# A change to a kernel

A Trainium2 kernel in raw Bass. Each change is traced through the code before it is run; then its result is given, and at the end why.

## The inputs

From the reference program:

~~~python
kernel_name = 'mk_flamingo_gated_d4_seqx_r8_f4e1b5'
~~~

The reference program's inputs, by name, type and shape:

~~~text
x: float32 [128, 64, 128]
ctx_1024: float32 [128, 64, 128]
mask_1x1xSxS2_ik0: int32 [1, 1, 64, 64]
mask_BxS2_bf0: bool [128, 64]
g_xattn: float32 [4]
g_ffn: float32 [4]
L0_ffn_in_proj_w: float32 [384, 128]
L0_ffn_in_proj_b: float32 [384]
L0_ffn_out_proj_w: float32 [128, 128]
L0_ffn_out_proj_b: float32 [128]
L0_ffn_ln1_g: float32 [128]
L0_ffn_ln1_b: float32 [128]
L0_ffn_ln2_g: float32 [128]
L0_ffn_ln2_b: float32 [128]
L0_ffn_wg: float32 [128, 8]
L0_ffn_w1: float32 [8, 128, 512]
L0_ffn_b1: float32 [8, 512]
L0_ffn_w2: float32 [8, 512, 128]
L0_ffn_b2: float32 [8, 128]
L1_xattn_w_sim: float32 [384]
L1_xattn_b_sim: float32 [1]
L1_xattn_W_qv: float32 [512, 128]
L1_xattn_b_qv: float32 [128]
L1_ffn_Wg: float32 [16, 128]
L1_ffn_W1: float32 [16, 128, 128]
L1_ffn_b1: float32 [16, 128]
L1_ffn_W2: float32 [16, 128, 128]
L1_ffn_b2: float32 [16, 128]
L1_ffn_W3: float32 [16, 128, 128]
L1_ffn_b3: float32 [16, 128]
L2_xattn_w_q: float32 [128, 128]
L2_xattn_b_q: float32 [128]
L2_xattn_w_k: float32 [128, 128]
L2_xattn_b_k: float32 [128]
L2_xattn_w_v: float32 [128, 128]
L2_xattn_b_v: float32 [128]
L2_xattn_w_o: float32 [128, 128]
L2_xattn_b_o: float32 [128]
L2_ffn_gamma: float32 [128]
L2_ffn_beta: float32 [128]
L2_ffn_router_w: float32 [8, 128]
L2_ffn_W1: float32 [8, 128, 512]
L2_ffn_W2: float32 [8, 512, 128]
L3_xattn_Wq: float32 [128, 128]
L3_xattn_bq: float32 [128]
L3_xattn_Wk: float32 [128, 128]
L3_xattn_bk: float32 [128]
L3_xattn_Wv: float32 [128, 128]
L3_xattn_bv: float32 [128]
L3_xattn_Wo: float32 [128, 128]
L3_xattn_bo: float32 [128]
L3_xattn_ln1_g: float32 [128]
L3_xattn_ln1_b: float32 [128]
L3_xattn_W1: float32 [128, 512]
L3_xattn_b1: float32 [512]
L3_xattn_W2: float32 [512, 128]
L3_xattn_b2: float32 [128]
L3_xattn_ln2_g: float32 [128]
L3_xattn_ln2_b: float32 [128]
L3_ffn_Wq: float32 [128, 128]
L3_ffn_routers: float32 [255, 128]
L3_ffn_leaf_keys: float32 [256, 128]
L3_ffn_leaf_values: float32 [256, 128]
L3_ffn_Wout_w: float32 [128, 128]
L3_ffn_Wout_b: float32 [128]
~~~

## The kernel

This version passes the check below. Parts that the changes do not touch are left out, as marked.

~~~python
from contextlib import ExitStack
import numpy as np
import concourse.bass as bass
from concourse import mybir
F32 = mybir.dt.float32
F32R = mybir.dt.float32r
U8 = mybir.dt.uint8
I32 = mybir.dt.int32
ALU = mybir.AluOpType
ACT = mybir.ActivationFunctionType
AX = mybir.AxisListType
P = 128
B, S, D = 128, 64, 128
TOKENS = B * S
TILES = TOKENS // P
G = 4
GROUPS = TILES // G
N = G * P
# ... lines 19 to 27 left out
L2_E, L2_H, L2_TEMP = 8, 512, 1.5
FFN = 512
LEAVES = 256
BIG = 3.4028234e38
def reuse(eng, sem, value):
    if not (isinstance(value, int) and value <= 0):
        eng.wait_ge(sem, value)
# ... lines 35 to 76 left out
        self.bank = [ctx.enter_context(nc.psum_tensor(f"bank{k}", [P, 512], F32)) for k in range(8)]
# ... lines 78 to 88 left out
    def sem(self, what):
        self.sems.append(self.nc.alloc_semaphore(f"{self.name}_{what}"))
        return self.sems[-1]
    def sb(self, what, shape, dt=F32):
        return self.ctx.enter_context(self.nc.sbuf_tensor(f"{self.name}_{what}", shape, dt))
class Ahead:
    def __init__(self, chip, ctx, name, **shapes):
        self.dram, self.names = chip.dram, [f"{name}_{what}" for what in shapes]
        self.tensors = [ctx.enter_context(chip.nc.sbuf_tensor(f"{name}_{what}_ahead", shape, F32))
                        for what, shape in shapes.items()]
        self.loaded = ctx.enter_context(chip.nc.semaphore(f"{name}_weights_ahead"))
    def start(self, sp):
        for tensor, name in zip(self.tensors, self.names):
            sp.dma_start(tensor[(slice(None),) * len(tensor.shape)], self.dram[name]).then_inc(self.loaded, DMA)
    def wait(self, eng):
        eng.wait_ge(self.loaded, len(self.tensors) * DMA)
class LayerNorm:
# ... lines 106 to 127 left out
    def vector_apply(self, v, i, tile, out, done):
        v.wait_ge(self.rstd_done, i + 1)
        for t in range(G):
            v.tensor_scalar(out[:, t, :], tile(t), self.mv[:, t, 0:1], self.rstd[:, t:t + 1],
                            ALU.subtract, ALU.mult).then_inc(done, 1)
def split_product(pe, out, high_low, moving):
    w_high, w_low = high_low
    m_high, m_low = moving
    pe.matmul(out, w_high, m_high, start=True, stop=False)
    pe.matmul(out, w_high, m_low, start=False, stop=False)
    return pe.matmul(out, w_low, m_high, start=False, stop=True)
# ... lines 139 to 165 left out
def l0_mix(chip):
    nc, dram, x_all, bank = chip.nc, chip.dram, chip.x_all, chip.bank
    with Phase(chip, "l0mix") as ph:
# ... lines 169 to 183 left out
        with nc.Block() as block:
# ... lines 185 to 193 left out
            def _(act):
# ... lines 195 to 202 left out
                for h in range(2):
                    act.wait_ge(stored[h], loads(GROUPS - 2 + h, h))
# ... lines 205 to 233 left out
def l0_attention(chip, y1_all, logits, ahead):
    nc, dram, x_all, bank, ident = chip.nc, chip.dram, chip.x_all, chip.bank, chip.ident
    H, HD0 = L0_HEADS, L0_HD
    scale = HD0 ** -0.5
    with Phase(chip, "l0att") as ph:
# ... lines 239 to 243 left out
        z, z_t = ph.sb("z", [P, 2, G, D]), ph.sb("z_t", [P, 2, N])
# ... lines 245 to 253 left out
        z_done, z_turned, z_t_done = ph.sem("z"), ph.sem("z_turned"), ph.sem("z_t")
# ... lines 255 to 276 left out
        with nc.Block() as block:
# ... lines 278 to 324 left out
            def _(pe):
# ... lines 326 to 330 left out
                def make_qk(i, h):
                    reuse(pe, v_out, i)
                    pe.wait_ge(z_t_done, i + 1)
                    pe.matmul(bank[6][:, :], wqkv[:, D:2 * D], z_t[:, h], start=True, stop=True).then_inc(k_made, 1)
                    pe.matmul(bank[7][:, :], wqkv[:, 0:D], z_t[:, h], start=True, stop=True).then_inc(q_made, 1)
# ... lines 336 to 396 left out
            def _(act):
                act.wait_ge(w_in, 9 * DMA)
                act.wait_ge(consts_done, 2)
                def z_out(i, h):
                    act.wait_ge(z_turned, i + 1)
                    act.activation(z_t[:, h], bank[6][:, :], ACT.Identity).then_inc(z_t_done, 1)
                def q_part(i, h):
                    act.wait_ge(q_made, i + 1)
                    act.activation(q_t[:, h], bank[7][:, :], ACT.Identity, bias=bq_scaled[:, 0:1], scale=scale)\
                        .then_inc(q_out, 1)
                def k_parts(i, h):
                    act.wait_ge(k_made, i + 1)
                    reuse(act, scored, (i - 1) * G)
                    for n in range(H):
                        act.activation(k_heads[:, h, :, n, :], bank[6][:, :].rearrange("p (t m) -> p t m", t=G),
                                       ACT.Identity, bias=k_bias[:, n:n + 1], scale=of_head[:, n:n + 1]).then_inc(k_out, 1)
# ... lines 413 to 418 left out
                def turned(i, t):
                    act.wait_ge(p_turned, i * G + t + 1)
                    reuse(act, o_made, i * G + t - 1)
                    act.activation(probs_t[:, t % 2].rearrange("p n q -> p (n q)"), bank[2][:, :], ACT.Identity)\
                        .then_inc(p_t_done, 1)
                def o_out(i, h):
                    act.wait_ge(o_made, i * G + G)
                    reuse(act, proj_done, i - 1)
                    act.activation(o_t[:, h], bank[4][:, :], ACT.Identity).then_inc(o_t_done, 1)
                def y1_out(i, h):
                    act.wait_ge(y1_turned, i + 1)
                    reuse(act, stored[h], loads(i - 2, h))
                    act.activation(y1_t[:, h], bank[3][:, :], ACT.Identity).then_inc(y1_t_done, 1)
                def store(i, h):
                    act.wait_ge(y1_t_done, i + 1)
                    act.dma_start(y1_t_dram[:, bass.ds(i, 1), :].rearrange("p a n -> p (a n)"), y1_t[:, h])\
                        .then_inc(stored[h], DMA)
                def front(i, h, *parts):
                    for part in parts or (z_out, k_parts, q_part):
                        part(i, h)
# ... lines 439 to 448 left out
                for h in range(2):
                    act.wait_ge(stored[h], loads(GROUPS - 2 + h, h))
            @block.vector
            def _(v):
# ... lines 453 to 486 left out
                def keep_logits(i):
                    v.wait_ge(gated, i + 1)
                    v.tensor_scalar(logits[:, bass.ds(i * G, G), :],
# ... lines 490 to 513 left out
def l0_route(chip, logits, weight, ahead, w12, b12):
    nc, dram, bank = chip.nc, chip.dram, chip.bank
    E, C = L0_E, L0_FF // P
    with Phase(chip, "l0route") as ph:
        w1_t, w2 = ahead.tensors
# ... lines 519 to 530 left out
        with nc.Block() as block:
# ... lines 532 to 542 left out
            def _(act):
# ... lines 544 to 546 left out
                for half in range(2):
                    act.activation(w12[:, half * 4:half * 4 + 4, :].rearrange("p e d -> p (e d)"), bank[1 + half][:, :],
                                   ACT.Identity).then_inc(merged_out, 1)
            @block.tensor
            def _(pe):
                ahead.wait(pe)
# ... lines 553 to 566 left out
            def _(v):
# ... lines 568 to 570 left out
                v.tensor_tensor(shifted[:, :, :], logits[:, :, :], wide(best), ALU.subtract).then_inc(done, 1)
# ... lines 572 to 603 left out
def l0_experts(chip, y1_all, weight, w12, b12):
    nc, dram, x_all, bank, ident = chip.nc, chip.dram, chip.x_all, chip.bank, chip.ident
    E = L0_E
    with Phase(chip, "l0moe") as ph:
        ln = LayerNorm(ph, "ln")
        ln_g, ln_b = ph.sb("ln_g", [P, D]), ph.sb("ln_b", [P, D])
        y1_t = ph.sb("y1_t", [P, 2, N])
        w_now, w_t = ph.sb("w_now", [P, 2, G, E]), ph.sb("w_t", [E, N])
        acc, normed = ph.sb("acc", [P, 2, G, D]), ph.sb("normed", [P, 2, G, D])
        w_in, affine = ph.sem("w_in"), ph.sem("affine")
# ... lines 614 to 617 left out
        y1_t_dram = dram["y1_t"].rearrange("p (g n) -> p g n", g=GROUPS)
# ... lines 619 to 621 left out
        with nc.Block() as block:
            @block.sync
            def _(sp):
                for dst, name in ((ln_g, "l0_ln2_g"), (ln_b, "l0_ln2_b")):
                    sp.dma_start(dst[:, :], dram[name]).then_inc(w_in, DMA)
                def main(i, h, nxt):
                    def load(g):
                        reuse(sp, made, (g - 1) * 2 * G)
                        sp.dma_start(y1_t[:, h], y1_t_dram[:, bass.ds(g, 1), :].rearrange("p a n -> p (a n)"))\
# ... lines 631 to 637 left out
                for h in range(2):
                    sp.wait_ge(stored[h], loads(GROUPS - 2 + h, h))
            @block.gpsimd
            def _(pool):
                pool.wait_ge(affine, 2)
# ... lines 643 to 686 left out
            def _(act):
                def front(i, h):
                    act.wait_ge(w_turned, i + 1)
                    reuse(act, biased, i)
                    act.activation(w_t[:, :], bank[6][0:E, :], ACT.Identity).then_inc(w_t_done, 1)
                    act.wait_ge(biased, i + 1)
                    reuse(act, normed_done, (i - 1) * G)
                    act.activation(acc[:, h].rearrange("p t d -> p (t d)"), bank[7][:, :], ACT.Identity)\
# ... lines 695 to 697 left out
            def _(v):
                v.wait_ge(w_in, 2 * DMA)
                v.tensor_scalar(ln_g[:, :], ln_g[:, :], tanh_g, None, ALU.mult).then_inc(affine, 1)
                v.tensor_scalar(ln_b[:, :], ln_b[:, :], tanh_g, None, ALU.mult).then_inc(affine, 1)
                def take_weights(i, h):
                    reuse(v, w_turned, i - 1)
                    reuse(v, used, (i - 1) * G * E)
                    v.tensor_scalar(w_now[:, h], weight[:, bass.ds(i * G, G), :], 1.0, None, ALU.mult)\
# ... lines 706 to 740 left out
def l1_mix(chip, ahead):
    nc, dram, x_all, bank, ident = chip.nc, chip.dram, chip.x_all, chip.bank, chip.ident
    with Phase(chip, "l1mix") as ph:
# ... lines 744 to 746 left out
        ctx, ctx_t = ph.sb("ctx", [P, 2, G, D]), ph.sb("ctx_t", [P, 2, N])
        e, e_t = ph.sb("e", [P, 2, G, D]), ph.sb("e_t", [P, 2, N])
        e_late, e_t_late = ph.sb("e_late", [P, 2, G, D]), ph.sb("e_t_late", [P, 2, N])
        key_t = ph.sb("key_t", [P, 2, N])
        top, own = ph.sb("top", [P, G]), ph.sb("own", [P, 2, G])
        sim, rsum = ph.sb("sim", [P, G, S]), ph.sb("rsum", [P, G])
        attn, attn_t = ph.sb("attn", [P, G, 2, S]), ph.sb("attn_t", [P, N])
        peak, peak_sum = ph.sb("peak", [G, 2]), ph.sb("peak_sum", [G, 2])
        pick, pick_two = ph.sb("pick", [G, 2, 2, S]), ph.sb("pick_two", [P, G, 2])
        hq_t, ehq_t, ehc_t = ph.sb("hq_t", [P, 2, N]), ph.sb("ehq_t", [P, N]), ph.sb("ehc_t", [P, N])
        out = ph.sb("out", [P, N])
# ... lines 758 to 774 left out
        ctx_t_dram = dram["ctx_t"].rearrange("p (g n) -> p g n", g=GROUPS)
        tanh_g = chip.tanh_g[:, 1:2]
        tiles = lambda ap: ap.rearrange("p (t d) -> p t d", t=G)
        with nc.Block() as block:
            @block.sync
            def _(sp):
# ... lines 781 to 786 left out
                def load_ctx(i, h):
                    reuse(sp, hq_done, i - 1)
                    sp.dma_start(ctx[:, h], group_of(ctx_dram, i)).then_inc(ctx_in[h], DMA)
                    sp.dma_start(ctx_t[:, h], ctx_t_dram[:, bass.ds(i, 1), :].rearrange("p a n -> p (a n)"))\
# ... lines 791 to 794 left out
                def main(i, h, nxt):
                    ago(i, 0, lambda g: load_ctx(g, h))
                    ago(i, -2, lambda g: load_x(g, h))
                    if isinstance(i, int) and i == 1:
                        ahead.start(sp)
# ... lines 800 to 806 left out
            def _(pe):
# ... lines 808 to 812 left out
                def similarity(i, h):
# ... lines 814 to 817 left out
                    for t in range(G):
                        for b in range(2):
                            c = slice(t * P + b * S, t * P + (b + 1) * S)
# ... lines 821 to 853 left out
                def mix(i, h):
# ... lines 855 to 858 left out
                    for t in range(G):
                        c = slice(t * P, (t + 1) * P)
# ... lines 861 to 873 left out
            def _(act):
                def e_out(i, h):
                    act.wait_ge(e_turned, i + 1)
                    reuse(act, e_t_kept, i - 1)
                    act.activation(e_t[:, h], bank[0][:, :], ACT.Identity).then_inc(e_t_done, 1)
                def keep_e(i, h):
                    act.wait_ge(e_done, i * G + G)
                    reuse(act, hc_made, i - 1)
                    act.activation(e_late[:, h], e[:, h], ACT.Identity).then_inc(e_kept, 1)
                    act.wait_ge(e_t_done, i + 1)
                    reuse(act, mixed, i - 1)
                    act.activation(e_t_late[:, h], e_t[:, h], ACT.Identity).then_inc(e_t_kept, 1)
# ... lines 886 to 888 left out
                def attention_out(i):
                    act.wait_ge(attn_turned, i + 1)
                    act.activation(attn_t[:, :], bank[3][:, :], ACT.Identity).then_inc(attn_t_done, 1)
                def hq_part(i, h):
                    act.wait_ge(hq_done, i + 1)
                    reuse(act, mixed, i - 1)
                    act.activation(hq_t[:, h], bank[4][:, :], ACT.Identity).then_inc(hq_out, 1)
# ... lines 896 to 907 left out
            def _(v):
# ... lines 909 to 924 left out
                def rows(i, h):
# ... lines 926 to 928 left out
                    v.tensor_tensor(sim[:, :, :], scores, wide(top), ALU.subtract).then_inc(shifted, 1)
# ... lines 930 to 933 left out
                def normalize_rows(i):
# ... lines 935 to 940 left out
                    for b in range(2):
                        r = slice(b * S, (b + 1) * S)
                        v.tensor_tensor(attn[r, :, b, :], sim[r, :, :], rsum[r, :].unsqueeze(2).to_broadcast([S, G, S]),
                                        ALU.mult).then_inc(attn_done, 1)
                def shift_pick(i, h):
# ... lines 946 to 949 left out
                    v.tensor_tensor(pick[:, h], maxima, over(peak), ALU.subtract).then_inc(pick_shifted, 1)
# ... lines 951 to 998 left out
def l1_ffn(chip, ahead):
    nc, dram, x_all, bank, ident = chip.nc, chip.dram, chip.x_all, chip.bank, chip.ident
    E, EG, PER = L1_E, L1_GROUPS, L1_E // L1_GROUPS
    with Phase(chip, "l1ffn") as ph:
        ln = LayerNorm(ph, "ln")
        w1, w3, w2 = ahead.tensors
# ... lines 1005 to 1007 left out
        z, z_t = ph.sb("z", [P, G, D]), ph.sb("z_t", [P, N])
        z_high, z_low = ph.sb("z_high", [P, 2, N], F32R), ph.sb("z_low", [P, 2, N], F32R)
# ... lines 1010 to 1016 left out
        w_t = ph.sb("w_t", [E, 2, N])
        K = 4
        act1, act3, hid = ph.sb("act1", [P, K, N]), ph.sb("act3", [P, K, N]), ph.sb("hid", [P, K, N])
        bias, acc = ph.sb("bias", [P, G, D]), ph.sb("acc", [P, G, D])
        w_in, ones_set = ph.sem("w_in"), ph.sem("ones_set")
        z_done, z_turned, z_t_done = ph.sem("z"), ph.sem("z_turned"), ph.sem("z_t")
# ... lines 1023 to 1033 left out
        with nc.Block() as block:
# ... lines 1035 to 1040 left out
            def _(pool):
                pool.memset(ones[:, :], 1.0).then_inc(ones_set, 1)
                ahead.wait(pool)
# ... lines 1044 to 1051 left out
                def split_weights(i, h):
                    for e in range(0, E, 4):
                        for k, source in enumerate((w1, w3)):
                            pool.wait_ge(w_high_done, e // 2 + k + 1)
                            pool.tensor_tensor(w13_low[:, k, e:e + 4, :], source[:, e:e + 4, :],
                                               w13_high[:, k, e:e + 4, :].bitcast(F32), ALU.subtract)\
# ... lines 1058 to 1060 left out
                def front(i, h, *parts):
                    for part in parts or (rstd, split_weights, lead):
                        part(i, h)
# ... lines 1064 to 1070 left out
            def _(pe):
                pe.wait_ge(w_in, 5 * DMA)
                ahead.wait(pe)
# ... lines 1074 to 1077 left out
                def router(i, h):
                    pe.wait_ge(z_t_done, i + 1)
                    reuse(pe, bias_out, i)
                    for t in range(G):
                        for b in range(2):
                            r = slice(b * S, (b + 1) * S)
                            mm = pe.matmul(bank[7][r, t * E:(t + 1) * E], z_t[:, t * P + b * S:t * P + (b + 1) * S],
                                           wg[:, :], start=True, stop=True)
                    mm.then_inc(gated, 1)
                def weights(i, h):
# ... lines 1088 to 1092 left out
                def front(i, h, *parts):
                    for part in parts or (turn, router, weights, lead0, lead1):
                        part(i, h)
# ... lines 1096 to 1099 left out
                def hidden(i, h, e):
# ... lines 1101 to 1106 left out
                    split_product(pe, bank[1 + k][:, :], (w13_high[:, 0, e, :], w13_low[:, 0, e, :]), z_parts)\
                        .then_inc(made1, 1)
                    reuse(pe, act3_done, i * E + e - 1)
                    split_product(pe, bank[3 + k][:, :], (w13_high[:, 1, e, :], w13_low[:, 1, e, :]), z_parts)\
# ... lines 1111 to 1119 left out
                def main(i, h, nxt):
# ... lines 1121 to 1125 left out
                    for e in range(E):
# ... lines 1127 to 1131 left out
                        for at, part in ((6, turn), (8, router), (E - 1, weights)):
                            if e == at:
                                nxt(part)
                over_groups(front, main, pe)
            @block.scalar
            def _(act):
                act.wait_ge(w_in, 5 * DMA)
                ahead.wait(act)
                for e in range(0, E, 4):
                    for k, source in enumerate((w1, w3)):
                        act.activation(w13_high[:, k, e:e + 4, :], source[:, e:e + 4, :], ACT.Identity).then_inc(w_high_done, 1)
                def z_out(i, h):
                    act.wait_ge(z_turned, i + 1)
                    reuse(act, gated, i)
                    act.activation(z_t[:, :], bank[0][:, :], ACT.Identity).then_inc(z_t_done, 1)
                    act.activation(z_high[:, h], bank[0][:, :], ACT.Identity).then_inc(z_high_done, 1)
# ... lines 1148 to 1151 left out
                def weights_out(i, h):
                    act.wait_ge(w_turned, i + 1)
                    act.activation(w_t[:, h], bank[0][0:E, :], ACT.Identity).then_inc(w_t_done, 1)
                def front(i, h, *parts):
                    for part in parts or (z_out, gates, weights_out, lead):
                        part(i, h)
                def drain(i, e):
# ... lines 1159 to 1163 left out
                    act.activation(act3[:, e % K], bank[3 + e % 2][:, :], ACT.Identity, bias=b3[:, e:e + 1])\
# ... lines 1165 to 1168 left out
                def main(i, h, nxt):
                    act.wait_ge(biased, i + 1)
                    reuse(act, used, (i - 1) * E + 1)
                    act.activation(bias[:, :, :].rearrange("p t d -> p (t d)"), bank[7][:, :], ACT.Identity)\
                        .then_inc(bias_out, 1)
                    for e in range(2, E):
                        drain(i, e)
                        for at, part in ((8, z_out), (10, gates)):
                            if e == at:
                                nxt(part)
# ... lines 1179 to 1181 left out
            def _(v):
                v.wait_ge(w_in, 5 * DMA)
                ahead.wait(v)
# ... lines 1185 to 1189 left out
                def z_rest(i, h):
                    v.wait_ge(z_high_done, i + 1)
                    reuse(v, made3, (i - 1) * E)
                    v.tensor_tensor(z_low[:, h], bank[0][:, :], z_high[:, h].bitcast(F32), ALU.subtract)\
# ... lines 1194 to 1274 left out
                def front(i, h, *parts):
                    for part in parts or (stats, apply, z_rest, choose_groups, choose_experts, weigh):
                        part(i, h)
# ... lines 1278 to 1290 left out
                def main(i, h, nxt):
                    for e in range(E):
                        add_output(i, h, e)
                        for at_e, part in ((0, stats), (4, apply), (8, z_rest), (9, choose_groups), (11, choose_experts), (12, weigh)):
                            if e == at_e:
                                nxt(part)
# ... lines 1297 to 1310 left out
class Gathered:
# ... lines 1312 to 1318 left out
    def pool_slots(self, pool, i, h):
        reuse(pool, self.joined, (i - 1) * self.picks.K * G)
        pool.tensor_copy(self.slot[:, h], self.picks.slot[:, :, bass.ds(i * G, G)]).then_inc(self.slot_done, 1)
    def pool_gather(self, pool, i, h, n):
# ... lines 1323 to 1326 left out
        pool.indirect_dma_start(out=self.rows[:, h, t, k, :], out_offset=None, in_=self.picks.rows_out,
                                in_offset=bass.IndirectOffsetOnAxis(ap=self.slot[:, h, k, t:t + 1], axis=0))\
            .then_inc(self.landed[h], DMA)
    def vector(self, v, i, h):
        K = self.picks.K
        v.tensor_copy(self.share[:, :, :], self.picks.share[:, :, bass.ds(i * G, G)]).then_inc(self.share_done, 1)
# ... lines 1333 to 1351 left out
def cross_attention(chip, name, gate, masked_scores, after, joins, ahead=None):
    nc, dram, x_all, bank, ident = chip.nc, chip.dram, chip.x_all, chip.bank, chip.ident
# ... lines 1354 to 1358 left out
    with Phase(chip, name) as ph:
# ... lines 1360 to 1363 left out
        ctx_t = ph.sb("ctx_t", [P, 2, N])
        z, z_t = ph.sb("z", [P, 2, G, D]), ph.sb("z_t", [P, N])
# ... lines 1366 to 1368 left out
        rsum, o, o_t = ph.sb("rsum", [P, 2, 2 * HP, 2]), ph.sb("o", [P, G, D]), ph.sb("o_t", [P, N])
# ... lines 1370 to 1372 left out
        z_done, z_turned, z_t_done = ph.sem("z"), ph.sem("z_turned"), ph.sem("z_t")
# ... lines 1374 to 1384 left out
        ctx_t_dram = dram["ctx_t"].rearrange("p (g n) -> p g n", g=GROUPS)
        tanh_g = chip.tanh_g[:, gate:gate + 1]
        half_rows = lambda b: slice(b * S, (b + 1) * S)
        with nc.Block() as block:
            @block.sync
            def _(sp):
# ... lines 1391 to 1396 left out
                def step(i, h):
                    reuse(sp, v_made, i - 1)
                    sp.dma_start(ctx_t[:, h], ctx_t_dram[:, bass.ds(i, 1), :].rearrange("p a n -> p (a n)"))\
                        .then_inc(ctx_in[h], DMA)
                    if ahead and isinstance(i, int) and i == 1:
                        ahead.start(sp)
                each_group(step, sp)
            @block.gpsimd
            def _(pool):
# ... lines 1406 to 1413 left out
                def shift(i, u):
                    pool.wait_ge(topped, i * U + u + 1)
                    row = probs[:, u].rearrange("p (j k) -> p j k", k=S)
                    pool.tensor_tensor(row, row, top[:, u, :].unsqueeze(2).to_broadcast([P, J, S]), ALU.subtract)\
                        .then_inc(shifted, 1)
                def front(i, h, *parts):
                    for part in parts or (rstd,):
                        part(i, h)
# ... lines 1422 to 1434 left out
            def _(pe):
                pe.wait_ge(w_in, 9 * DMA)
                def halves_of(dst, w, src, done):
                    moving = src.rearrange("p (t b s) -> p t b s", t=G, b=2)
                    for b in range(2):
                        for f in range(F):
                            mm = pe.matmul(dst[half_rows(b), f * N // 2:(f + 1) * N // 2],
# ... lines 1442 to 1450 left out
                def make_q(i, h):
                    pe.wait_ge(z_t_done, i + 1)
                    halves_of(bank[6], wq, z_t[:, :], q_made)
# ... lines 1454 to 1492 left out
                def front(i, h, *parts):
                    for part in parts or (make_k, turn_z, make_q, make_v):
                        part(i, h)
# ... lines 1496 to 1514 left out
            def _(act):
# ... lines 1516 to 1518 left out
                def z_out(i, h):
                    act.wait_ge(z_turned, i + 1)
                    act.activation(z_t[:, :], bank[6][:, :], ACT.Identity).then_inc(z_t_done, 1)
                def q_parts(i, h):
                    act.wait_ge(q_made, i + 1)
                    reuse(act, scored, (i - 1) * U)
                    for b in range(2):
                        for f in range(F):
                            r = half_rows(b)
                            act.activation(q_blocks[r, h, f, :, b * S:(b + 1) * S],
                                           bank[6][r, f * N // 2:(f + 1) * N // 2].rearrange("p (t s) -> p t s", t=G),
                                           ACT.Identity, bias=q_bias[r, f:f + 1], scale=scale).then_inc(q_out, 1)
                def k_parts(i, h, which):
# ... lines 1532 to 1534 left out
                    for j, f in (divmod(n, F) for n in which):
                        act.activation(k_heads[:, h, f, :, j, :],
                                       bank[7][:, f * N // 2:(f + 1) * N // 2].rearrange("p (t s) -> p t s", t=G),
                                       ACT.Identity, bias=k_bias[:, f, j:j + 1], scale=of_head[:, j:j + 1])\
# ... lines 1539 to 1544 left out
                def turned(i, u):
                    act.wait_ge(p_turned, i * U + u + 1)
                    reuse(act, pv_done, i * U + u - 1)
                    act.activation(probs_t[:, u % 2].rearrange("p a q -> p (a q)"), bank[2 + u % 2][:, :],
                                   ACT.Identity).then_inc(p_t_done, 1)
                def front(i, h, *parts):
                    for part in parts or (*k_at, z_out, q_parts):
                        part(i, h)
                def o_out(i):
                    act.wait_ge(o_turned, i + 1)
                    act.activation(o_t[:, :], bank[5][:, :], ACT.Identity).then_inc(o_t_done, 1)
# ... lines 1556 to 1563 left out
            def _(v):
# ... lines 1565 to 1596 left out
                def front(i, h, *parts):
                    for part in parts or (stats, apply, value_rows, table):
                        part(i, h)
# ... lines 1600 to 1646 left out
class PaddingCaps:
# ... lines 1648 to 1656 left out
    def table(self, v, i, h):
        v.tensor_scalar(self.maskf[:, :], self.mask[:, bass.ds(i * G * S, G * S)], 1.0, None, ALU.min)\
# ... lines 1659 to 1694 left out
        nc, sb = chip.nc, lambda what, shape, dt=F32: ctx.enter_context(nc.sbuf_tensor(f"{name}_{what}", shape, dt))
        self.K, self.E, self.NT = picks, experts, tiles
# ... lines 1697 to 1702 left out
def l2_ffn(chip, ahead, picks):
    nc, dram, x_all, bank, ident = chip.nc, chip.dram, chip.x_all, chip.bank, chip.ident
    E, C, K, NT, STRIDE = L2_E, L2_H // P, picks.K, picks.NT, picks.stride
    T = 4 * G
    CHUNKS = TILES // T
    QUADS = NT // 4
    RING = 8
    with Phase(chip, "l2ffn") as ph:
        w1, w2 = ahead.tensors
# ... lines 1712 to 1718 left out
        z, z_t = ph.sb("z", [P, TILES, D]), ph.sb("z_t", [P, 2, N])
        best, place, shifted = ph.sb("best", [P, T]), ph.sb("place", [P, T, E]), ph.sb("shifted", [P, T, E])
        prob, hot, below = ph.sb("prob", [P, T, E]), ph.sb("hot", [P, K, T, E]), ph.sb("below", [P, T, E])
        sel, cum = ph.sb("sel", [P, E, T + 1]), ph.sb("cum", [P, E, T + 1])
        spot, taken, weight = ph.sb("spot", [P, T, E]), ph.sb("taken", [P, K, T, E]), ph.sb("weight", [P, K, T])
        rsum = ph.sb("rsum", [P, T])
        full, n_tiles, ends = ph.sb("full", [P, E, TILES]), ph.sb("n_tiles", [P, E]), ph.sb("ends", [P, E])
        past, tile_e, before = ph.sb("past", [P, NT, E]), ph.sb("tile_e", [P, NT]), ph.sb("before", [P, NT])
# ... lines 1727 to 1732 stand in the diff
        gain_done, z_done, x_done = ph.sem("gain"), ph.sem("z"), ph.sem("x")
        z_turned, z_t_done, gated = ph.sem("z_turned"), ph.sem("z_t"), ph.sem("gated")
        route, exped, placed = ph.sem("route_steps"), ph.sem("exped"), ph.sem("placed")
# ... lines 1736 to 1741 stand in the diff
        tanh_g = chip.tanh_g[:, 6:7]
        ROUTE = 23
        CONSTS = 9
        rows_out = picks.rows_out.rearrange("(q t p) d -> q p t d", t=4, p=P)
        def chunk(c):
            return slice(c * T, (c + 1) * T)
        with nc.Block() as block:
            @block.sync
            def _(sp):
# ... lines 1751 to 1759 left out
                for e in range(E):
                    r = sp.value_load(pad_row[0:1, e:e + 1], min_val=0, max_val=E * STRIDE - P)
                    sp.dma_start(picks.rows_in[bass.ds(r, P), :], zeros[:, :]).then_inc(padded, DMA)
# ... lines 1763 to 1765 left out
                def load(j):
# ... lines 1767 to 1769 left out
                    sp.dma_start(xs[:, j % RING, :], picks.rows_in[bass.ds(r, P), :]).then_inc(x_in[j % RING], DMA)
# ... lines 1771 to 1773 left out
                for q in range(QUADS + 2):
                    if q < QUADS:
# ... lines 1776 to 1779 left out
                for h in range(2):
                    sp.wait_ge(stored[h], (QUADS + 1 - h) // 2 * DMA)
            @block.gpsimd
            def _(pool):
# ... lines 1784 to 1794 left out
                def scatter(i):
                    pool.wait_ge(routed, i // 4 + 1)
                    for t in range(G):
                        for k in range(K):
                            n = i * G + t
                            pool.indirect_dma_start(
                                out=picks.rows_in,
                                out_offset=bass.IndirectOffsetOnAxis(ap=slot_in[:, k, n:n + 1], axis=0),
                                in_=z[:, n, :], in_offset=None).then_inc(scattered, DMA)
                root(0)
                for i in range(GROUPS):
                    if i + 1 < GROUPS:
# ... lines 1807 to 1809 left out
                for i in range(GROUPS - 5, GROUPS):
                    scatter(i)
            @block.tensor
            def _(pe):
# ... lines 1814 to 1819 left out
                def router(i):
# ... lines 1821 to 1823 left out
                    for t in range(G):
                        at = (i % 4 * G + t) * E
                        for b in range(2):
                            r = slice(b * S, (b + 1) * S)
                            mm = pe.matmul(bank[1 + i // 4 % 2][r, at:at + E],
                                           z_t[:, i % 2, t * P + b * S:t * P + (b + 1) * S], wr[:, :],
# ... lines 1830 to 1837 left out
                for i in range(GROUPS):
# ... lines 1839 to 1844 left out
                chosen = {}
                def turn(q):
                    for t in range(4):
                        j = q * 4 + t
                        pe.wait_ge(x_in[j % RING], (j // RING + 1) * DMA)
                    pe.wait_ge(z_t_done, GROUPS)
                    reuse(pe, turned_out, q)
# ... lines 1852 to 1863 stand in the diff
                    transposes(pe, bank[3 + j % 2], [hid[:, j % 2, c * P:(c + 1) * P] for c in range(C)], ident)\
                        .then_inc(hid_turned, 1)
                def output(j):
                    q, t = j // 4, j % 4
                    pe.wait_ge(hid_t_done, j + 1)
                    if t == 0:
                        reuse(pe, y_done, q - 1)
                    for c in range(C):
                        mm = pe.matmul(bank[5 + q % 2][:, t * D:(t + 1) * D], hid_t[:, j % 2, c * P:(c + 1) * P],
                                       w2[:, bass.ds(chosen[j], 1), c, :].rearrange("p a d -> p (a d)"),
                                       start=(c == 0), stop=(c == C - 1))
# ... lines 1875 to 1880 stand in the diff
                turn_hidden(0)
                for j in range(NT):
                    if j % 4 == 1 and j // 4 + 1 < QUADS:
                        turn(j // 4 + 1)
                    if j + 2 < NT:
                        hidden(j + 2)
                    if j + 1 < NT:
                        turn_hidden(j + 1)
                    output(j)
            @block.scalar
            def _(act):
                act.wait_ge(w_in, CONSTS * DMA)
                def affine(buffer, done):
                    act.activation(buffer, bank[0][:, :], ACT.Identity, bias=beta[:, 0:1], scale=gamma[:, 0:1])\
                        .then_inc(done, 1)
# ... lines 1896 to 1902 stand in the diff
                    if i and i % 4 == 0:
                        exps(i // 4 - 1)
                exps(CHUNKS - 1)
                def x_out(q):
                    act.wait_ge(turned, q + 1)
# ... lines 1908 to 1913 stand in the diff
                    act.activation(hid[:, j % 2], bank[1 + j % 2][:, :], ACT.Silu).then_inc(hid_done, 1)
                x_out(0)
                silu(0)
                for j in range(NT):
                    if j % 4 == 1 and j // 4 + 1 < QUADS:
                        x_out(j // 4 + 1)
                    if j + 1 < NT:
                        silu(j + 1)
            @block.vector
            def _(v):
# ... lines 1924 to 1944 left out
                def apply(i):
# ... lines 1946 to 1949 left out
                    for t in range(G):
                        v.tensor_scalar(z[:, i * G + t, :], x_all[:, i * G + t, :], mv[:, h, t, 0:1],
                                        roots[:, h, 1, t:t + 1], ALU.subtract, ALU.mult).then_inc(z_done, 1)
# ... lines 1953 to 1958 left out
                def choose(c):
# ... lines 1960 to 1969 left out
                    step(v.tensor_tensor(shifted[:, :, :], logits, wide(best), ALU.subtract))
# ... lines 1971 to 2027 left out
                def tile_list():
# ... lines 2029 to 2048 left out
                    next_step(v.tensor_tensor(before[:, :], numbers[:, :], before[:, :], ALU.subtract))
# ... lines 2050 to 2052 left out
                def output_slots():
# ... lines 2054 to 2060 left out
                    next_step(v.tensor_tensor(ends[:, :], ends[:, :], n_tiles[:, :], ALU.subtract))
                    next_step(v.scalar_tensor_tensor(out=ends[:, :], in0=ends[:, :], scalar=float(P), in1=base[:, :],
                                                     op0=ALU.mult, op1=ALU.subtract))
                    next_step(v.tensor_copy(jump[:, 0:1], ends[:, 0:1]))
                    next_step(v.tensor_tensor(jump[:, 1:E], ends[:, 1:E], ends[:, 0:E - 1], ALU.subtract))
# ... lines 2066 to 2068 left out
                                              jump[:, :].unsqueeze(1).to_broadcast([P, K * TILES, E]), ALU.mult))
                    next_step(v.tensor_reduce(moved[:, :, :].rearrange("p k t -> p (k t)"), inside[:, :, :], AX.X, ALU.add))
                    v.tensor_tensor(picks.slot[:, :, :], spots[:, :, :], moved[:, :, :], ALU.add).then_inc(table, 1)
                norm(0)
                for i in range(GROUPS):
                    if i + 1 < GROUPS:
                        norm(i + 1)
                    apply(i)
# ... lines 2077 to 2083 stand in the diff
                    v.tensor_copy(hid_t[:, j % 2], bank[3 + j % 2][:, :]).then_inc(hid_t_done, 1)
                def y_out(q):
                    v.wait_ge(made_y, q * 4 + 4)
# ... lines 2087 to 2094 stand in the diff
                        y_out(j // 4)
class NormToY:
    def __init__(self, ph, chip, out_bias, y_all):
        self.chip, self.out_bias, self.y_all = chip, out_bias, y_all
        self.ln = LayerNorm(ph, "ln1")
        self.gain, self.bias = ph.sb("ln1_g", [P, D]), ph.sb("ln1_b", [P, D])
        self.residual, self.normed = ph.sb("residual", [P, G, D]), ph.sb("normed", [P, G, D])
        self.gain_in, self.res_done, self.normed_done = ph.sem("gain_in"), ph.sem("res"), ph.sem("normed")
# ... lines 2103 to 2132 left out
def l3_mlp(chip, y_all):
    nc, dram, x_all, bank, ident = chip.nc, chip.dram, chip.x_all, chip.bank, chip.ident
    C = FFN // P
    with Phase(chip, "l3mlp") as ph:
        ln = LayerNorm(ph, "ln")
        w1, w2, b1 = ph.sb("w1", [P, FFN]), ph.sb("w2", [P, C, D]), ph.sb("b1", [P, C])
        w1_high, w1_low = ph.sb("w1_high", [P, FFN], F32R), ph.sb("w1_low", [P, FFN], F32R)
        b2, ln_g, ln_b = ph.sb("b2", [P, D]), ph.sb("ln_g", [P, D]), ph.sb("ln_b", [P, D])
        y, hid = ph.sb("y", [P, 2, G, D]), ph.sb("hid", [P, 2, C, N])
        y_high, y_low = ph.sb("y_high", [P, 2, N], F32R), ph.sb("y_low", [P, 2, N], F32R)
        y_b2, res, normed = ph.sb("y_b2", [P, 2, G, D]), ph.sb("res", [P, G, D]), ph.sb("normed", [P, 2, G, D])
        w_in, affine, w_high_done, w_low_done = ph.sem("w_in"), ph.sem("affine"), ph.sem("w_high"), ph.sem("w_low")
        y_done, y_turned, y_high_done, y_low_done = ph.sem("y"), ph.sem("y_turned"), ph.sem("y_high"), ph.sem("y_low")
        made_h, hid_done, made_o, res_done = ph.sem("made_h"), ph.sem("hid"), ph.sem("made_o"), ph.sem("res")
# ... lines 2147 to 2150 left out
        with nc.Block() as block:
            @block.sync
            def _(sp):
                for dst, name in ((w1[:, :], "l3_w1"), (w2[:, :, :], "l3_w2"), (b1[:, :], "l3_b1"),
# ... lines 2155 to 2157 left out
            def _(pool):
                pool.wait_ge(w_in, 6 * DMA)
                pool.wait_ge(affine, 2)
# ... lines 2161 to 2174 left out
            def _(pe):
# ... lines 2176 to 2181 left out
                def hidden(i, h):
                    pe.wait_ge(y_low_done, i + 1)
                    for c in range(C):
                        col = slice(c * P, (c + 1) * P)
                        reuse(pe, hid_done, (i - 1) * C + c + 1)
                        split_product(pe, bank[2 + c][:, :], (w1_high[:, col], w1_low[:, col]),
                                      (y_high[:, h], y_low[:, h])).then_inc(made_h, 1)
# ... lines 2189 to 2202 left out
            def _(act):
                act.wait_ge(w_in, 6 * DMA)
                act.activation(w1_high[:, :], w1[:, :], ACT.Identity).then_inc(w_high_done, 1)
                def fetch(i, h):
                    reuse(act, y_turned, i - 1)
                    act.activation(y[:, h], group_of(y_all, i), ACT.Identity).then_inc(y_done, 1)
                def y_out(i, h):
                    act.wait_ge(y_turned, i + 1)
                    reuse(act, made_h, (i - 1) * C)
                    act.activation(y_high[:, h], bank[0][:, :], ACT.Identity).then_inc(y_high_done, 1)
                def gelus(i, h):
                    reuse(act, made_o, i - 1)
                    for c in range(C):
                        act.wait_ge(made_h, i * C + c + 1)
# ... lines 2217 to 2228 left out
            def _(v):
                v.wait_ge(w_in, 6 * DMA)
                v.tensor_scalar(ln_g[:, :], ln_g[:, :], tanh_g, None, ALU.mult).then_inc(affine, 1)
                v.tensor_scalar(ln_b[:, :], ln_b[:, :], tanh_g, None, ALU.mult).then_inc(affine, 1)
                v.wait_ge(w_high_done, 1)
                v.tensor_tensor(w1_low[:, :], w1[:, :], w1_high[:, :].bitcast(F32), ALU.subtract).then_inc(w_low_done, 1)
                def y_rest(i, h):
                    v.wait_ge(y_high_done, i + 1)
                    reuse(v, made_h, (i - 1) * C)
                    v.tensor_tensor(y_low[:, h], bank[0][:, :], y_high[:, h].bitcast(F32), ALU.subtract)\
# ... lines 2239 to 2259 left out
def l3_tree(chip):
    nc, dram, x_all, bank, ident = chip.nc, chip.dram, chip.x_all, chip.bank, chip.ident
    NODES, C = LEAVES - 1, LEAVES // P
    with Phase(chip, "l3tree") as ph:
# ... lines 2264 to 2266 left out
        z, z_t = ph.sb("z", [P, 2, G, D]), ph.sb("z_t", [P, 2, N])
        gate, lp = ph.sb("gate", [P, 2, G, LEAVES]), ph.sb("lp", [P, 2, 2, G, LEAVES])
        lp_t, out, x_out = ph.sb("lp_t", [P, C, N]), ph.sb("out", [P, G, D]), ph.sb("x_out", [P, 2, G, D])
        w_in, merged, merged_out = ph.sem("w_in"), ph.sem("merged"), ph.sem("merged_out")
        z_done, z_turned, z_t_done = ph.sem("z"), ph.sem("z_turned"), ph.sem("z_t")
# ... lines 2272 to 2279 left out
        with nc.Block() as block:
            @block.sync
            def _(sp):
# ... lines 2283 to 2288 left out
                for h in range(2):
                    sp.wait_ge(stored[h], loads(GROUPS - 2 + h, h))
# ... lines 2291 to 2297 left out
            def _(pe):
# ... lines 2299 to 2309 left out
                def node_scores(i, h):
                    pe.wait_ge(z_t_done, i + 1)
                    reuse(pe, gate_done, i * 2)
                    for t in range(G):
                        c = (t % 2) * LEAVES
                        mm = pe.matmul(bank[1 + t // 2][:, c:c + NODES], z_t[:, h, t * P:(t + 1) * P],
# ... lines 2316 to 2342 left out
            def _(act):
                def z_out(i, h):
                    act.wait_ge(z_turned, i + 1)
                    reuse(act, gated, (i - 1) * 2)
                    act.activation(z_t[:, h], bank[0][:, :], ACT.Identity).then_inc(z_t_done, 1)
# ... lines 2348 to 2354 left out
                def leaves_out(i):
                    reuse(act, summed, i)
                    for c in range(C):
                        act.wait_ge(lp_turned, i * C + c + 1)
                        act.activation(lp_t[:, c], bank[3 + c][:, :], ACT.Identity).then_inc(lp_t_done, 1)
# ... lines 2360 to 2368 left out
            def _(v):
# ... lines 2370 to 2380 left out
                def tree(i, h, steps):
                    for level in steps:
# ... lines 2383 to 2393 left out
                        v.tensor_tensor(kids[:, :, :, 0], src[:, :, 0:n], kids[:, :, :, 1], ALU.subtract)\
# ... lines 2395 to 2415 left out
def build(nc, dram):
    with ExitStack() as ctx:
# ... lines 2418 to 2420 left out
        with ExitStack() as l0:
# ... lines 2422 to 2424 left out
            ahead = Ahead(chip, l0, "l0", w1_t=[P, L0_E, L0_FF // P, D], w2=[P, L0_E, L0_FF // P, D])
            l0_attention(chip, y1_all, logits, ahead)
            w12 = l0.enter_context(nc.sbuf_tensor("l0_w12", [P, L0_E, D], F32))
            b12 = l0.enter_context(nc.sbuf_tensor("l0_b12", [L0_E, D], F32))
            l0_route(chip, logits, weight, ahead, w12, b12)
            l0_experts(chip, y1_all, weight, w12, b12)
        with ExitStack() as l1:
            ahead = Ahead(chip, l1, "l1", w1=[P, L1_E, P], w3=[P, L1_E, P], w2=[P, L1_E, D])
            l1_mix(chip, ahead)
            l1_ffn(chip, ahead)
        picks = Picks(chip, ctx, "l2", 2, L2_E, 136)
        with ExitStack() as l2:
            ahead = Ahead(chip, l2, "l2", w1=[P, L2_E, L2_H], w2=[P, L2_E, L2_H // P, D])
            cross_attention(chip, "l2", 2, QueryKeyCaps, AddToX, AsItIs, ahead)
            l2_ffn(chip, ahead, picks)
# ... lines 2440 to 2444 left out
def layouts(i):
# ... lines 2446 to 2452 left out
    out = {
# ... lines 2454 to 2507 left out
        "l2_w2": i["L2_ffn_W2"].reshape(L2_E, L2_H // P, P, D).transpose(2, 0, 1, 3),
# ... lines 2509 to 2546 left out
~~~

## The check

Each version is built for the chip and then run in the instruction-level simulator with its race detector on. The run must end, and the outputs must be finite and agree with the reference within bounds. A version can fail by a data race, a semaphore race, a deadlock, NaN or inf, wrong values, a read of memory that it has not written, or a refusal by the build. The simulator fills memory that was never written with NaN and refuses most reads of bytes that still belong to an earlier tile. The race detector takes semaphore waits and drains, with what follows from them, as order. Queue order serves between TensorE's matmuls and transposes, except in the row-tile case below; on another engine it does not order a compute instruction's write after an earlier compute instruction's read, whatever the distance. It also counts as data races, when nothing orders them, two engines on one PSUM bank and 32-partition quadrant, reads included; two matmuls from different row tiles of one tiling mode into one bank and quadrant; and two Pool instructions in which different Q7 cores both read or both write the same 16 partitions, the cores being counted from each operand's start partition. A wait on an engine's compute instruction covers its earlier compute instructions. Most reads of SBUF or PSUM bytes last written under another tensor's name are refused, padding included.

## Change 1, to the kernel above

~~~diff
--- before.py
+++ after.py
@@ -1727,6 +1727,8 @@
         pad_row, tile_row, tile_of_e = ph.sb("pad_row", [P, E], I32), ph.sb("tile_row", [P, NT], I32), ph.sb("tile_of_e", [P, NT], I32)
         spots, slot_in = ph.sb("spots", [P, K, TILES]), ph.sb("slot_in", [P, K, TILES], I32)
         inside, jump, moved = ph.sb("inside", [P, K * TILES, E]), ph.sb("jump", [P, E]), ph.sb("moved", [P, K, TILES])
+        w1_high, w1_low = ph.sb("w1_high", [P, E, L2_H], F32R), ph.sb("w1_low", [P, E, L2_H], F32R)
+        x_high, x_low = ph.sb("x_high", [P, 2, N], F32R), ph.sb("x_low", [P, 2, N], F32R)
         xs, hid, hid_t, y = ph.sb("xs", [P, RING, D]), ph.sb("hid", [P, 2, L2_H]), ph.sb("hid_t", [P, 2, L2_H]), ph.sb("y", [P, 2, N])
         w_in, filled = ph.sem("w_in"), ph.sem("filled")
         stats_done, mv_done, spread_done, roots_done = ph.sem("stats"), ph.sem("mv"), ph.sem("spread"), ph.sem("roots")
@@ -1736,6 +1738,8 @@
         routed, counted, table, listed = ph.sem("routed"), ph.sem("counted"), ph.sem("table"), ph.sem("listed")
         scattered, padded = ph.sem("scattered"), ph.sem("padded")
         x_in = [ph.sem(f"x_in{k}") for k in range(RING)]
+        w1_high_done, w1_low_done, x_high_done, x_low_done = (ph.sem("w1_high"), ph.sem("w1_low"), ph.sem("x_high"),
+                                                              ph.sem("x_low"))
         stored = [ph.sem("stored0"), ph.sem("stored1")]
         turned, turned_out, made_h, hid_done = ph.sem("turned"), ph.sem("turned_out"), ph.sem("made_h"), ph.sem("hid")
         hid_turned, hid_t_done, made_y, y_done = ph.sem("hid_turned"), ph.sem("hid_t"), ph.sem("made_y"), ph.sem("y")
@@ -1852,12 +1856,11 @@
                     transposes(pe, bank[0], [xs[:, (q * 4 + t) % RING, :] for t in range(4)], ident).then_inc(turned, 1)
                 def hidden(j):
                     chosen[j] = pe.value_load(tile_of_e[0:1, j:j + 1], min_val=0, max_val=E - 1)
-                    pe.wait_ge(turned_out, j // 4 + 1)
+                    pe.wait_ge(x_low_done, j // 4 + 1)
                     reuse(pe, hid_done, j - 1)
-                    t = j % 4
-                    pe.matmul(bank[1 + j % 2][:, :], z_t[:, j // 4 % 2, t * P:(t + 1) * P],
-                              w1[:, bass.ds(chosen[j], 1), :].rearrange("p a f -> p (a f)"), start=True, stop=True)\
-                        .then_inc(made_h, 1)
+                    part = (slice(None), j // 4 % 2, slice(j % 4 * P, (j % 4 + 1) * P))
+                    weights = [w[:, bass.ds(chosen[j], 1), :].rearrange("p a f -> p (a f)") for w in (w1_high, w1_low)]
+                    split_product(pe, bank[1 + j % 2][:, :], (x_high[part], x_low[part]), weights).then_inc(made_h, 1)
                 def turn_hidden(j):
                     pe.wait_ge(hid_done, j + 1)
                     reuse(pe, hid_t_done, j - 1)
@@ -1875,6 +1878,7 @@
                     mm.then_inc(made_y, 1)
                 pe.wait_ge(listed, 2)
                 ahead.wait(pe)
+                pe.wait_ge(w1_low_done, E)
                 turn(0)
                 hidden(0)
                 hidden(1)
@@ -1896,7 +1900,11 @@
                 def exps(c):
                     act.wait_ge(route, c * ROUTE + 2)
                     act.activation(prob[:, :, :], shifted[:, :, :], ACT.Exp, scale=1.0 / L2_TEMP).then_inc(exped, 1)
+                ahead.wait(act)
                 for i in range(GROUPS):
+                    if i >= GROUPS - E:
+                        e = i - GROUPS + E
+                        act.activation(w1_high[:, e], w1[:, e, :], ACT.Identity).then_inc(w1_high_done, 1)
                     act.wait_ge(z_turned, i + 1)
                     reuse(act, gated, i - 1)
                     affine(z_t[:, i % 2], z_t_done)
@@ -1908,6 +1916,8 @@
                     act.wait_ge(gated, GROUPS)
                     reuse(act, made_h, (q - 1) * 4)
                     affine(z_t[:, q % 2], turned_out)
+                    reuse(act, x_low_done, q - 1)
+                    affine(x_high[:, q % 2], x_high_done)
                 def silu(j):
                     act.wait_ge(made_h, j + 1)
                     reuse(act, hid_turned, j - 1)
@@ -2077,7 +2087,17 @@
                     if i and i % 4 == 0:
                         choose(i // 4 - 1)
                 choose(CHUNKS - 1)
+                for e in range(E):
+                    v.wait_ge(w1_high_done, e + 1)
+                    v.tensor_tensor(w1_low[:, e], w1[:, e, :], w1_high[:, e].bitcast(F32), ALU.subtract)\
+                        .then_inc(w1_low_done, 1)
                 tile_list()
+                def x_rest(q):
+                    v.wait_ge(x_high_done, q + 1)
+                    v.wait_ge(turned_out, q + 1)
+                    reuse(v, made_h, (q - 1) * 4)
+                    v.tensor_tensor(x_low[:, q % 2], z_t[:, q % 2], x_high[:, q % 2].bitcast(F32), ALU.subtract)\
+                        .then_inc(x_low_done, 1)
                 def hid_out(j):
                     v.wait_ge(hid_turned, j + 1)
                     reuse(v, made_y, j - 1)
@@ -2087,8 +2107,11 @@
                     reuse(v, stored[q % 2], q // 2 * DMA)
                     v.tensor_copy(y[:, q % 2], bank[5 + q % 2][:, :]).then_inc(y_done, 1)
                 hid_out(0)
+                x_rest(0)
                 output_slots()
                 for j in range(NT):
+                    if j % 4 == 1 and j // 4 + 1 < QUADS:
+                        x_rest(j // 4 + 1)
                     if j + 1 < NT:
                         hid_out(j + 1)
                     if j % 4 == 3:
~~~

### Trace

1. The diff, hunk by hunk:
   - SBUF: `w1_high`, `w1_low` [128, 8, 512] F32R, 16 KiB per partition each. `x_high`, `x_low` [128, 2, 512] F32R, 4 KiB each.
   - Semaphores: `w1_high_done`, `w1_low_done`, `x_high_done`, `x_low_done`.
   - PE `hidden`: the wait on `turned_out` becomes one on `x_low_done`. One matmul becomes three through `split_product`, into `bank[1 + j % 2]`.
   - PE: `pe.wait_ge(w1_low_done, E)` before `turn(0)`.
   - ACT: `ahead.wait(act)`, and eight copies into `w1_high` in the routing loop.
   - ACT `x_out`: a second `affine`, from `bank[0]` into `x_high`.
   - DVE: an eight-trip loop for `w1_low` before `tile_list()`, and a new `x_rest(q)` reading `z_t` and `x_high`, writing `x_low`.
   - DVE order: `x_rest(0)` after `hid_out(0)`; `x_rest(j // 4 + 1)` at the top of the loop trip when `j % 4 == 1`.

2. Space and semaphores. Growth is 16 + 16 + 4 + 4 = 40 KiB per partition. Printed large holders are `x_all` (64 × 128 × 4 = 32 KiB, by its indices), `z` 32 KiB, `w1` and `w2` 16 KiB each, `xs`, `hid`, `hid_t`, `y`, `z_t` at 4 KiB each, `inside` 4 KiB with K = 2, and `past` 4.25 KiB if NT is 136. With the 40 KiB that is near 165 KiB, against the roughly 208 KiB usable that the Trainium skill's SBUF page gives. Some tensors are in left-out lines, so the total cannot be formed; no printed line points to an overflow. Four more semaphores cannot be counted against the rest either.

3. Legality of operands. `split_product` gets stationary `x_high[part]`, a [128, 128] slice, and moving a slice of `w1_high`, [128, 512]; both are F32R. The output is 512 fp32, one 2 KiB bank. The first matmul has `start=True`, the last `stop=True`, and no other matmul to that bank stands between them. DVE reads two SBUF inputs, both starting at partition 0, and writes SBUF. These forms draw no objection.

4. Weights. ACT does `ahead.wait(act)`, then at i = 8 to 15 copies e = i − 8, that is 0 to 7, each with `then_inc(w1_high_done, 1)`. DVE waits e + 1, so 1 to 8, and increments `w1_low_done` to 8. PE waits for 8. Is `w1_high` visible to PE without its own wait? `w1_low_done` = 8 follows DVE's wait on `w1_high_done` 8, so it is. Can this part block? At i = 15 ACT waits on `z_turned`, fed by the routing, and DVE's loop stands after `choose(CHUNKS - 1)`, which needs `exps`. ACT's copies need only the loaded weights, so the routing ends and PE passes its new wait.

5. Question: does `bank[0]` race now that ACT reads it twice per quad? `turned_out` is incremented by the first `affine`, and `turn(q + 1)` on PE waits `turned_out` q + 1, which does not cover the second read. PE order: `turn(1)` comes at j = 1, after `hidden(0)`, `hidden(1)` and `hidden(2)`. `hidden(0)` waits `x_low_done` 1, and DVE increments that after waiting `x_high_done` 1, the second `affine`. In general `turn(q + 1)` at j = 4q + 1 follows `hidden(4q)`, which waits `x_low_done` q + 1. The bank is ordered.

6. Question: is `z_t[:, q % 2]` overwritten while `x_rest(q − 2)` still reads it? ACT's first `affine` waits `made_h` (q − 1) × 4. For q = 2 that is 4, so `hidden(3)` is complete, and it stood after a wait on `x_low_done` 1, the end of `x_rest(0)`. The same wait covers PE's reads of `x_high[:, 0]`. On DVE, `x_low[:, 0]` is rewritten by `x_rest(2)` after `made_h` 4. These rewrites close.

7. Now the order of the first trip of the tile loop, for each engine:
   - PE: `turn(0)`, `hidden(0)`, `hidden(1)`, `turn_hidden(0)`.
   - ACT: `x_out(0)`, `silu(0)`.
   - DVE: `tile_list()`, `hid_out(0)`, `x_rest(0)`, `output_slots()`.
   PE's `turn(0)` increments `turned` to 1. ACT's `x_out(0)` raises `turned_out` and `x_high_done` to 1; `reuse(act, x_low_done, -1)` emits no wait. ACT then stops in `silu(0)` at `act.wait_ge(made_h, 1)`.

8. Who raises `made_h` to 1? Only `hidden(0)`, which first does `pe.wait_ge(x_low_done, 0 // 4 + 1)`, a wait for 1. The only increment of `x_low_done` is in `x_rest`, and the first call is `x_rest(0)`. On DVE that call stands after `hid_out(0)`, whose first line is `v.wait_ge(hid_turned, j + 1)`, a wait for 1.

9. Can `hid_turned` reach 1 by another road? It is incremented by `turn_hidden(0)`, which on PE stands after `hidden(0)` and `hidden(1)`, and itself waits `hid_done` 1. `hid_done` comes from `silu(0)`, which waits `made_h` 1. So the ring is: DVE at `hid_turned` 1, PE at `x_low_done` 1, with ACT at `made_h` 1. PE cannot move to `turn_hidden(0)` and DVE cannot move to `x_rest(0)`, since each engine runs its own stream in order.

10. Was the order harmless earlier? Formerly `hidden(0)` waited only `turned_out` 1, which ACT supplies without needing `hid_out(0)` or anything after it on DVE, so `hid_out(0)` could come first. The new wait on `x_low_done` made PE depend on DVE's `x_rest(0)`, which stands after `hid_out(0)`.

11. Later calls for comparison: `x_rest(1)` stands at j = 1, before `hid_out(2)` and after `hid_out(1)`. PE at j = 1 does `turn(1)` and `hidden(3)`, and `hidden(4)` waits `x_low_done` 2 at j = 2. `hid_out(1)` needs `turn_hidden(1)`, issued at j = 0 after `hidden(2)`, so that placement would not stall. Only the first call is misplaced.

12. Weighing. The buffer rewrites and the bank reuse are ordered through `made_h` and `x_low_done`. The ring at quad 0 is met on every schedule, with no alternative increment of any of its three semaphores. The forecast is a hang once the routing is done: PE at `hidden(0)`, DVE at `hid_out(0)`, ACT at `silu(0)`.

Verdict before the run: it deadlocks (chance of passing: 2 in 100).

### Result

The version deadlocked.

~~~text
DeadlockException: Deadlock detected!
simulate(): machine quiescent with 8 timeline(s) still parked — deadlock:
  Core 0: DVE waits for PE, PE waits for DVE.
  The program has branches, so an instruction said to be still to come may never run.
  Core 0: DVE is stuck at I-24520 (TensorCopy, kernel.py:2104): l2ffn_hid_turned (Sem146) is 0 and must be >= 1. PE I-15636 (Matmult, kernel.py:145) would add 1, but comes 16 instructions after I-30738, where PE is stuck; 135 more instructions would add to it.
  Core 0: PE is stuck at I-30738 (FusedRegOps, just before kernel.py:136): l2ffn_x_low (Sem139) is 0 and must be >= 1. DVE I-24523 (TensorTensor, kernel.py:2099) would add 1, but comes 2 instructions after I-24520, where DVE is stuck; 33 more instructions would add to it.
  Core 0: PL is stuck at I-25188 (EventSemaphore, just before kernel.py:87): barrier_Pool_Activation_PE_DVE_SP_gather (Sem96) is 0 and must be >= 4. ACT I-25179 (Drain, just after kernel.py:1924) would add 1, but comes 370 instructions after I-23227, where ACT is stuck; 31 more instructions would add to it.
  Core 0: SP is stuck at I-12923 (DMACopy, kernel.py:1777): l2ffn_y (Sem149) is 0 and must be >= 1. DVE I-24554 (TensorCopy, kernel.py:2108) would add 1, but comes 20 instructions after I-24520, where DVE is stuck; 33 more instructions would add to it.
  Core 0: ACT is stuck at I-23227 (Activation, kernel.py:1924): l2ffn_made_h (Sem144) is 0 and must be >= 1. PE I-15610 (
~~~

## Trying a fix

Steps 7 to 9 found this fault. The DVE line is `hid_out(0)` at `l2ffn_hid_turned` 0, the PE line `hidden(0)` at `l2ffn_x_low` 0, the ACT line `silu(0)` at `l2ffn_made_h` 0. `x_rest(0)` must precede `hid_out(0)`; the ACT line is cut.

~~~diff
--- before.py
+++ after.py
@@ -2107,6 +2107,6 @@
                     reuse(v, stored[q % 2], q // 2 * DMA)
                     v.tensor_copy(y[:, q % 2], bank[5 + q % 2][:, :]).then_inc(y_done, 1)
+                x_rest(0)
                 hid_out(0)
-                x_rest(0)
                 output_slots()
                 for j in range(NT):
~~~

`x_rest(0)` needs only `x_high_done` 1 and `turned_out` 1, both from ACT's `x_out(0)`, so PE gets `x_low_done` 1 and the ring opens. Later quads call `x_rest(q + 1)` before any `hid_out` that needs it. The build was reached, so space holds. The swap adds no wait or access. What remains is a race or wrong values that the hang hid; `made_h` and `x_low_done` cover the rewrites of `z_t`, `x_high`, `x_low` and `bank[0]`. Chance of passing: 94 in 100.

The patched version passed the check.

The pass confirms that `x_rest(0)` ahead of `hid_out(0)` opens the ring, and that no race or wrong value lay behind the hang in the simulator; the patched version was not run on a chip. The patch cures the fault by moving one call: it adds no wait and gives up nothing of the change. The later `x_rest` calls already stand early enough, so no other place needs mending.

## Why change 1 failed

The rule comes from the code: a wait placed in front of its own cause on one in-order engine stream never ends. In the kernel before the change `hidden(0)` waited for `turned_out` 1, which ACT raises without needing `hid_out(0)` or anything after it on DVE. A chip would hang too: the Trainium skill's page on debugging hangs lists an unsatisfiable set of semaphore waits as a cause.

The trace in hindsight. Steps 7 to 9 decided it, and their ring holds. One phrase of step 7 is wrong: the calls that it lines up stand just before the tile loop, not in its first trip, which changes nothing in the ring. The message's counts of further instructions make 136 tiles and 34 quads, and fit the NT of 136 that step 2 only supposed.

Step 2 rested on left-out tensors and semaphores; the version built, which settles that the space and semaphores suffice. Steps 5 and 6, on `bank[0]`, `z_t` and the `x_high`/`x_low` slots, lay beyond the hang in that run; the patched version keeps those lines and shows no race in the simulator. Step 11's claim that later `x_rest` calls do not stall is likewise borne out by that pass.

To carry over. When a change makes one engine wait on a new product of a second engine, check, for the first trip and the later ones, that the second engine issues that product before any wait that only work behind the new wait can meet, be it directly or through a third engine.
